# A change to a kernel

A Trainium2 kernel in raw Bass. Each change is traced through the code before it is run; then its result is given, and at the end why.

## The inputs

From the reference program:

~~~python
kernel_name = 'mk_macaron_d1_jaxref_r8_4b6b0a'
~~~

The reference program's inputs, by name, type and shape:

~~~text
L0_attn_x: float32 [1, 2048, 256]
L0_attn_w_project: float32 [768, 256]
L0_attn_w_out: float32 [256, 256]
L0_ffn_gate_W_packed: int32 [2048, 128]
L0_ffn_gate_scales: float32 [2048, 8]
L0_ffn_up_W_packed: int32 [2048, 128]
L0_ffn_up_scales: float32 [2048, 8]
L0_ffn_down_W_packed: int32 [256, 1024]
L0_ffn_down_scales: float32 [256, 64]
~~~

## The kernel

This version passes the check below. Parts that the changes do not touch are left out, as marked.

~~~python
import concourse.bass as bass
from concourse import mybir
from contextlib import ExitStack
def macaron_block(nc, x, w_project, w_out, gate_packed, gate_scales, up_packed, up_scales,
                  down_packed, down_scales, out):
    f32, f16, i32 = mybir.dt.float32, mybir.dt.float16, mybir.dt.int32
    ALU, ACT, AX = mybir.AluOpType, mybir.ActivationFunctionType, mybir.AxisListType
    P = 128
    T, D = x.shape[1], x.shape[2]
    F = gate_packed.shape[0]
    BLK = D // gate_scales.shape[1]
    HEADS, HD = 16, D // 16
    TT = T // P
    CT = 512
    NCH = T // CT
    TPC = CT // P
    NT = F // P
    KT = D // P
    NJ = NT // 2
    EPS = 1e-5
    GH = 4
    NG = HEADS // GH
    NPAIR = HEADS // 2
    BIG = 30000.0
    MSCALE = 256.0
    MSCALE_PAIR = 0x5C005C00
    EXP_SCALE = float(HD) ** -0.5
    X_POW, W_POW, P_POW, V_POW = 11, 12, 14, 6
    I_POW = -8
    FP4_POW = 14
    ctx = ExitStack()
    with ctx:
        def sb(name, shape, dt):
            return ctx.enter_context(nc.sbuf_tensor(name, shape, dt))
        def sem(name):
            return ctx.enter_context(nc.semaphore(name))
        xres = sb("xres", [P, TT * D], f32)
        yn = sb("yn", [P, TPC, D], f32)
        xT = sb("xT", [P, 2, 2, KT, CT], f16)
        wg = sb("wg", [P, 2, KT, F], f16)
        wu = sb("wu", [P, 2, KT, F], f16)
        wd = sb("wd", [P, NT, 2 * D], f16)
        wp = sb("wp", [P, 2, KT, 3 * D], f16)
        wo = sb("wo", [P, KT, 2 * D], f16)
        v1 = sb("v1", [P, TT, HEADS, HD + 1], f32)
        ident = sb("ident", [P, P], f32)
        big_id = sb("big_id", [P, P], f16)
        tri_a = sb("tri_a", [P, P], f16)
        tri_b = sb("tri_b", [P, P], f16)
        zero_rows = sb("zero_rows", [2, P], f16)
        sg = sb("sg", [P, NT, D // BLK], f32)
        su = sb("su", [P, NT, D // BLK], f32)
        sd = sb("sd", [P, KT, F // BLK], f32)
        amax = sb("amax", [P, 5], f32)
        amax_all = sb("amax_all", [P, 5], f32)
        pow_r = sb("pow_r", [P, 5], f32)
        pow_i = sb("pow_i", [P, 5], f32)
        mul_w = sb("mul_w", [P, 5], f32)
        gelu_in = sb("gelu_in", [P, 1], f32)
        kappa = sb("kappa", [P, 1], f32)
        s_down = sb("s_down", [P, 1], f32)
        s_qk = sb("s_qk", [P, 1], f32)
        s_out = sb("s_out", [P, 1], f32)
        tmp1 = sb("tmp1", [P, 1], f32)
        stats = sb("stats", [P, TPC, 6], f32)
        mv = sb("mv", [P, TPC, 2], f32)
        neg_mean = sb("neg_mean", [P, TPC], f32)
        rstd = sb("rstd", [P, TPC], f32)
        minus_half = sb("minus_half", [P, TPC], f32)
        half_sum = sb("half_sum", [P, 2, D], f32)
        m_part = sb("m_part", [P, 2, 2, 16], f32)
        m_split = sb("m_split", [P, 2, 2, 2, 8], f16)
        m_rows = sb("m_rows", [32, 2, P], f16)
        ident16 = sb("ident16", [P, P], f16)
        att = sb("att", [P, 2, D], f32)
        attT = sb("attT", [P, 2, 2, KT, P], f16)
        recip = sb("recip", [P, 2, HEADS], f32)
        oT = sb("oT", [P, NG, CT], f32)
        qreg = sb("qreg", [P, 2, 2, NPAIR, CT], f16)
        kreg = sb("kreg", [P, NPAIR, T], f16)
        wreg = sb("wreg", [P, 8, CT], f32)
        qflat = qreg[:, :, :, :, :].rearrange("p c h a t -> p (c h a t)")
        inter = qflat.rearrange("p (s n t) -> p s n t", s=2, n=NT)
        kflat = kreg[:, :, :].rearrange("p a t -> p (a t)").bitcast(i32)
        gate_nat, up_nat, down_nat = (kflat[:, k * 2048:(k + 1) * 2048] for k in range(3))
        proj_nat = kflat[:, 6144:6144 + 1536].bitcast(f32)
        out_nat = kflat[:, 7680:8192].bitcast(f32)
        code_pair = [[oT[:, 2 * k + m, :].bitcast(i32) for m in range(2)] for k in range(2)]
        v_flat = v1[:, :, :, :].rearrange("p a h e -> p (a h e)")
        vals = [v_flat[:, 1024 * k:1024 * (k + 1)] for k in range(4)]
        gelu_ring = wreg[:, 0:3, :]
        prod_ring = wreg[:, 3:6, :]
        qk_flat = wreg[:, :, :].bitcast(f16).rearrange("p a b -> p (a b)")\
            .rearrange("p (r s m t) -> p r s m t", r=2, s=2, m=4)
        qk_dram = nc.dram_tensor("qk_split", [2, 4, P, T], f16, kind="Internal").ap()
        ps = ctx.enter_context(nc.psum_tensor("ps", [P, 8 * 512], f32))
        def bank(b, n=512, at=0):
            return ps[:, 512 * b + at:512 * b + at + n]
        s_scales, s_packed = sem("scales_in"), [sem(f"packed_in{k}") for k in range(3)]
        s_proj_in, s_out_in = sem("proj_in"), sem("w_out_in")
        s_x = [sem(f"x_in{k}") for k in range(NCH)]
        s_const = sem("constants")
        s_pool = sem("pool_step")
        s_dve = sem("dve_step")
        s_amax, s_amax_all = sem("amax"), sem("amax_all")
        s_scaled = sem("scales_scaled")
        s_code = sem("codes_decoded")
        s_vals = sem("weights_decoded")
        s_wt = sem("weights_transposed")
        s_wh, s_wl = sem("weights_high"), sem("weights_low")
        s_stats, s_yn = sem("stats_ready"), sem("normalised")
        s_xt, s_xh, s_xl = sem("x_transposed"), sem("xT_high"), sem("xT_low")
        s_gate, s_up = sem("gate_products"), sem("up_products")
        s_gelu, s_prod = sem("gelu_done"), sem("product_done")
        s_ihigh, s_inter = sem("inter_high"), sem("inter_ready")
        s_down_done, s_half, s_resid = sem("down_products"), sem("residual_half"), sem("residual_done")
        s_qk_ps, s_v_ps = sem("qk_products"), sem("v_products")
        s_qkh, s_qkl, s_v = sem("qk_high"), sem("qk_low"), sem("v_ready")
        s_qk_out, s_ones = sem("qk_in_dram"), sem("key_ones")
        s_kstack = [sem(f"key_stacks_in{k}") for k in range(NCH)]
        s_qstack = [sem(f"query_stacks_in{k}") for k in range(NCH)]
        s_qzero = sem("query_stacks_zeroed")
        s_slot, s_slot_read = sem("slot_written"), sem("slot_read")
        s_mneg = sem("maxima_ready")
        s_mdma = [sem("max_rows_in0"), sem("max_rows_in1")]
        s_score, s_p, s_pv, s_o = sem("scores"), sem("probs"), sem("pv_done"), sem("o_read")
        s_store = sem("stored")
        block = ctx.enter_context(nc.Block())
        NPIECE = 4
        pieces = [(m, q) for q in range(NPIECE) for m in range(2)] + [(2, q) for q in range(NPIECE)]
        groups = [(("gate", "up", "down")[m], 2 * q + a) for m, q in pieces for a in range(2)] + \
                 [("proj", j) for j in range(3)] + [("out", 0)]
        W_BANKS = 2
        FIRST_PIECES = 2
        behind = [[] for _ in range(NT)]
        for p, n in zip(range(FIRST_PIECES, 3 * NPIECE), (0, 1, 3, 4, 6, 8, 9, 10, 11, 12)):
            behind[n] += [2 * p, 2 * p + 1]
        behind[13] += [6 * NPIECE, 6 * NPIECE + 1]
        behind[14] += [6 * NPIECE + 2, 6 * NPIECE + 3]
        POWER_TILE, PROJ_TILE = 3, 6
        DECODE_AHEAD = 4
        LEAD = 1700
        steps = [(NG * c + g, c, g, j) for c in range(NCH) for g in range(NG) for j in range(TPC * (c + 1))]
        first_step = {}
        for t, (n, _, _, _) in enumerate(steps):
            first_step.setdefault(n, t)
        NGRP = NG * NCH
        def max_units(c, g):
            units = []
            for q in range(TPC):
                i = TPC * c + q
                n = P * (i + 1)
                if n <= 512:
                    for h in (0, 2):
                        units.append(([(h, i, 0, n), (h + 1, i, 0, n)], n, (0, q, h, 2)))
                else:
                    for h in range(GH):
                        units.append(([(h, i, 0, min(n, 1024))], min(n, 1024), (0, q, h, 1)))
                    if n > 1536:
                        for h in range(GH):
                            units.append(([(h, i, 1024, n)], n - 1024, (1, q, h, 1)))
                    elif n > 1024:
                        for h in (0, 2):
                            units.append(([(h, i, 1024, n), (h + 1, i, 1024, n)], n - 1024, (1, q, h, 2)))
            return units
        def columns(unit):
            return sum(k1 - k0 for _, _, k0, k1 in unit[2][0]) + 128
        def step_columns(t):
            _, c, _, j = steps[max(t, 0)]
            return min(CT, P * (TPC * (c + 1) - j)) + 128
        plan = {t: [] for t in range(-1, len(steps) + 1)}
        for n in range(NGRP):
            c, g = n // NG, n % NG
            units = [("unit", n, u) for u in max_units(c, g)]
            start, end = (end if n else 0), first_step[n]
            while sum(step_columns(k) for k in range(end, first_step[n])) < LEAD:
                end -= 1
            todo, done, t = sum(columns(u) for u in units), 0, start
            room = [step_columns(k) for k in range(start, end)]
            for u in units:
                while n and t < end - 1 and sum(room[:t + 1 - start]) * todo <= done * sum(room):
                    t += 1
                plan[max(t, -1) if n else -1].append(u)
                done += columns(u)
            plan[max(end - 1, -1)].append(("negate", n, None))
            plan[max(end, 0) if n else -1].append(("rows", n, None))
        first = plan[-1].index(("negate", 0, None))
        own_units, later = plan[-1][:first], [u for u in plan[-1][first + 1:] if u != ("rows", 0, None)]
        early = [own_units[2 * m:2 * m + 2] for m in range(4)]
        early[3].append(("negate", 0, None))
        early += [[("rows", 0, None)]] + [[] for _ in range(TPC - 1)]
        for k, u in enumerate(later):
            early[4 + TPC * k // len(later)].append(u)
        plan[-1] = [u for stage in early for u in stage]
        for c in range(NCH):
            for q in range(TPC):
                i = TPC * c + q
                for stage, kind in enumerate(("o", "split", "project")):
                    if c < NCH - 1:
                        plan[first_step[NG * (c + 1)] + 2 + q + stage].append((kind, i, None))
        for k in range(TPC + 2):
            for stage, kind in ((2, "project"), (1, "split"), (0, "o")):
                if 0 <= k - stage < TPC:
                    plan[len(steps)].append((kind, TPC * (NCH - 1) + k - stage, None))
        LN_STEP = first_step[NG + 1] + 1
        plan[LN_STEP].append(("statistics", 2 * NCH, None))
        plan[LN_STEP + 3].append(("transpose", 2 * NCH, None))
        in_slots = [(kind, n) for t in sorted(plan) for kind, n, _ in plan[t] if kind not in ("negate", "statistics")]
        place = {item: k + 1 for k, item in enumerate(in_slots) if item[0] != "unit"}
        score_bank, last_in_bank, user = [], [], {}
        for b in range(GH * len(steps)):
            k = b - GH * first_step[NGRP - 1]
            score_bank.append(b % 3 if k < 0 else (0, 1, 2, 4, 5, 6, 7)[k % 7])
            last_in_bank.append(user.get(score_bank[b]))
            user[score_bank[b]] = b
        @block.sync
        def _(sp):
# ... lines 218 to 221 left out
            sp.dma_start(sd[:, :, :], down_scales.rearrange("(k p) b -> p k b", p=P)).then_inc(s_scales, 16)
            for k, (dst, src) in enumerate(((gate_nat, gate_packed), (up_nat, up_packed))):
                sp.dma_start(dst.rearrange("p (j r) -> p j r", j=NJ),
                             src.rearrange("(j p two) c -> p j (two c)", p=P, two=2)).then_inc(s_packed[k], 16)
# ... lines 226 to 231 left out
            def stack_source(c, m0, half, part):
                return qk_dram[part, m0:m0 + 2, :, CT * c:CT * (c + 1)]\
                    .rearrange("m (p a d) t -> a d (m p) t", a=2, d=HD)[half]
            def load_keys(c, which):
                for k in which:
                    half, row = k // 3, k % 3
                    r = 64 * half + HD * row
                    sp.dma_start(kreg[r:r + HD, :, CT * c:CT * (c + 1)],
                                 stack_source(c, 2, half, (0, 0, 1)[row])).then_inc(s_kstack[c], 16)
            def load_queries(c):
                if c >= 2:
                    sp.wait_ge(s_score, GH * first_step[NG * (c - 1)])
                for half in range(2):
                    for row in range(3):
                        r = 64 * half + HD * row
                        sp.dma_start(qreg[r:r + HD, c % 2, half, :, :],
                                     stack_source(c, 0, half, (0, 1, 0)[row])).then_inc(s_qstack[c], 16)
                    if c >= 2:
                        r = 64 * half + 3 * HD
                        sp.dma_start(qreg[r:r + 2, c % 2, half, :, :].rearrange("r a (q t) -> r (a q) t", t=P),
                                     zero_rows[:, :].unsqueeze(1).to_broadcast([2, NPAIR * TPC, P]))\
                          .then_inc(s_qstack[c], 16)
            sp.wait_ge(s_ones, 1)
            for c in range(NCH):
                cols = slice(CT * c, CT * (c + 1))
                sp.wait_ge(s_qkl, 4 * c + 4)
                sp.dma_start(qk_dram[:, :, :, cols].rearrange("s m p t -> p s m t"),
# ... lines 259 to 266 left out
            for n in range(NGRP):
                c, g = n // NG, n % NG
                sp.wait_ge(s_slot_read, place['rows', n])
                for a in range(2):
                    r = 64 * a + 3 * HD
                    dst = qreg[r:r + 2, c % 2, a, 2 * g:2 * g + 2, :].rearrange("r a t -> r (a t)")
                    sp.dma_start(dst.rearrange("r (k q) -> r k q", q=P),
                                 m_rows[16 * a:16 * a + 16, n % 2, :]).then_inc(s_mdma[n % 2], 16)
# ... lines 275 to 278 left out
            for c in range(NCH):
                sp.wait_ge(s_resid, 1 + TPC * (NCH + c + 1))
                sp.dma_start(out[0, CT * c:CT * (c + 1), :].rearrange("(n p) d -> p n d", p=P),
                             xres[:, TPC * D * c:TPC * D * (c + 1)].rearrange("p (n d) -> p n d", d=D))\
                  .then_inc(s_store, 16)
            sp.wait_ge(s_store, 16 * NCH)
        def normalise(pool, own, job, chunk):
            pool.wait_ge(s_stats, job + 1)
            own(pool.tensor_scalar(neg_mean[:, :], mv[:, :, 0], -1.0, None, ALU.mult))
            own(pool.tensor_scalar(rstd[:, :], mv[:, :, 1], EPS, 2.0 ** (-2 * X_POW), ALU.add, ALU.mult))
            own(pool.tensor_tensor(rstd[:, :], rstd[:, :], minus_half[:, :], ALU.pow))
            if job:
                pool.wait_ge(s_xt, job)
            for n in range(TPC):
                last = pool.tensor_scalar(yn[:, n, :], xres[:, D * (TPC * chunk + n):D * (TPC * chunk + n + 1)],
                                          neg_mean[:, n:n + 1], rstd[:, n:n + 1], ALU.add, ALU.mult)
            last.then_inc(s_yn, 1)
        @block.gpsimd
        def _(pool):
            step = [0]
            def own(ins):
                ins.then_inc(s_pool, 1)
                step[0] += 1
                pool.wait_ge(s_pool, step[0])
            own(pool.memset(ident[:, :], 0.0))
            pool.affine_select(out=ident[:, :], in_=ident[:, :], compare_op=ALU.not_equal, fill=1.0,
                               base=0, pattern=[[-1, P]], channel_multiplier=1).then_inc(s_const, 1)
            own(pool.memset(minus_half[:, :], -0.5))
            own(pool.memset(ident16[:, :], 0.0))
            own(pool.affine_select(out=ident16[:, :], in_=ident16[:, :], compare_op=ALU.not_equal, fill=1.0,
                                   base=0, pattern=[[-1, P]], channel_multiplier=1))
            def all_reduce(k, cols):
                pool.wait_ge(s_amax, k)
                pool.partition_all_reduce(amax_all[:, cols], amax[:, cols], P, bass.bass_isa.ReduceOp.max)\
                    .then_inc(s_amax_all, 1)
            all_reduce(1, slice(0, 3))
            pool.wait_ge(s_scaled, 1)
            def decoded(n):
                m, q = pieces[n]
                pool.wait_ge(s_code, n + 1)
                if n >= 4:
                    pool.wait_ge(s_wt, 2 * (n - 4) + 2)
                rows = 4 if m < 2 else KT
                codes = [c.bitcast(f16).rearrange("p (r j two) -> p r j two", r=rows, two=2)[:, :, :, 1]
                         for c in code_pair[n % 2]]
                scales = (sg[:, 4 * q:4 * q + 4, :], su[:, 4 * q:4 * q + 4, :], sd[:, :, 16 * q:16 * q + 16])[m]
                for k in range(2):
                    dst = vals[n % 4].rearrange("p (r k j) -> p r k j", r=rows, k=2)[:, :, k, :]\
                        .rearrange("p r (b e) -> p r b e", e=BLK // 2)
                    last = pool.tensor_tensor(
                        dst, codes[k].rearrange("p r (b e) -> p r b e", e=BLK // 2),
                        scales.unsqueeze(3).to_broadcast(list(dst.shape)), ALU.mult)
                last.then_inc(s_vals, 1)
            for n in range(6):
                decoded(n)
                if n == 1:
                    normalise(pool, own, 0, 0)
            for n in range(NT):
                pool.wait_ge(s_ihigh, n + 1)
                pool.tensor_tensor(inter[:, 1, n, :], prod_ring[:, n % 3, :], inter[:, 0, n, :],
                                   ALU.subtract).then_inc(s_inter, 1)
                if behind[n] and behind[n][0] // 2 + DECODE_AHEAD < 3 * NPIECE:
                    decoded(behind[n][0] // 2 + DECODE_AHEAD)
                if n == POWER_TILE - 1:
                    all_reduce(2, slice(3, 5))
                if n == PROJ_TILE:
                    pool.wait_ge(s_scaled, 2)
                    pool.tensor_scalar(proj_nat, proj_nat, mul_w[:, 3:4], None, ALU.mult)
                    pool.tensor_scalar(out_nat, out_nat, mul_w[:, 4:5], None, ALU.mult).then_inc(s_scaled, 1)
                if n == 12:
                    normalise(pool, own, 1, 1)
            pool.memset(tri_a[:, :], -BIG)
            pool.memset(tri_b[:, :], -BIG)
            pool.memset(zero_rows[:, :], 0.0)
            own(pool.memset(big_id[:, :], 0.0))
            pool.affine_select(out=big_id[:, :], in_=big_id[:, :], compare_op=ALU.not_equal, fill=BIG,
                               base=0, pattern=[[-1, P]], channel_multiplier=1)
            pool.affine_select(out=tri_a[:, :], in_=tri_a[:, :], compare_op=ALU.is_gt, fill=0.0,
                               base=0, pattern=[[-1, P]], channel_multiplier=1)
            last = pool.affine_select(out=tri_b[:, :], in_=tri_b[:, :], compare_op=ALU.is_gt, fill=0.0,
                                      base=0, pattern=[[1, P]], channel_multiplier=-1)
            last.then_inc(s_const, 1)
            pool.wait_ge(s_const, 2)
            pool.wait_ge(s_wt, len(groups))
            pool.memset(v1[:, :, :, :], 1.0)
            pool.memset(kflat, MSCALE_PAIR).then_inc(s_ones, 1)
            pool.wait_ge(s_ones, 1)
            for job in range(2, 3 * NCH):
                normalise(pool, own, job, job % NCH)
                if job == NCH + 1:
                    pool.wait_ge(s_down_done, 1 + TPC * NCH)
                    pool.memset(qflat.bitcast(i32), 0).then_inc(s_qzero, 1)
                    pool.wait_ge(s_qzero, 1)
        def w_bank(k):
            return bank(4 + k % W_BANKS)
        def group_banks(k):
            kind, j = groups[k]
            src = w_bank(k).rearrange("p (k n) -> p k n", k=KT)
            if kind in ("gate", "up", "proj"):
                w = {"gate": wg, "up": wu, "proj": wp}[kind]
                return src, [w[:, s, :, 256 * j:256 * j + 256] for s in range(2)]
            w, a = (wd, 2 * j) if kind == "down" else (wo, 0)
            return src, [w[:, a:a + 2, D * s:D * s + D] for s in range(2)]
        def down_bank(n):
            return bank(4 + n % 2)
        XT_BANKS = ps[:, 6 * 512:8 * 512].rearrange("p (k t) -> p k t", k=KT)
        def copy_o(act, n, t):
            c, g = n // NG, n % NG
            if c and g == 0:
                act.wait_ge(s_slot, place["o", TPC * c - 1])
            act.wait_ge(s_pv, t)
            act.activation(oT[:, g, :], bank(3), ACT.Copy).then_inc(s_o, 1)
        @block.scalar
        def _(act):
            for k in range(NCH):
                if k == 1:
                    act.wait_ge(s_packed[1], 16)
                act.dma_start(xres[:, TPC * D * k:TPC * D * (k + 1)].rearrange("p (n d) -> p n d", d=D),
                              x[0, CT * k:CT * (k + 1), :].rearrange("(n p) d -> p n d", p=P)).then_inc(s_x[k], 16)
            act.sem_inc(s_gelu, 1)
            def weights_high(k):
                src, (high, _) = group_banks(k)
                act.wait_ge(s_wt, k + 1)
                act.activation(high, src, ACT.Copy).then_inc(s_wh, 1)
            def x_high(job, buf=0):
                act.wait_ge(s_xt, job + 1)
                act.activation(xT[:, buf, 0, :, :], XT_BANKS, ACT.Copy).then_inc(s_xh, 1)
            def ffn_chunk(cc, job, first=False):
                for n in range(NT):
                    act.wait_ge(s_gate, cc * NT + (n + 1))
                    act.wait_ge(s_prod, cc * NT + (1 if n < 3 else n - 1))
                    act.activation(gelu_ring[:, n % 3, :], bank(n % 2), ACT.Gelu_apprx_tanh,
                                   scale=gelu_in[:, 0:1]).then_inc(s_gelu, 1)
                    for k in behind[n] if first else ():
                        weights_high(k)
                if job is not None:
                    x_high(job)
            for k in range(2 * FIRST_PIECES):
                weights_high(k)
                if k == 3:
                    x_high(0)
            ffn_chunk(0, 1, first=True)
            with act.Fori(1, NCH - 1) as c:
                ffn_chunk(c, c + 1)
# ... lines 423 to 437 left out
            act.wait_ge(s_qk_out, 16 * NCH)
            for t, (n, c, g, j) in enumerate(steps):
                if n and t == first_step[n]:
                    read_o = (n - 1, t)
                else:
                    read_o = None
                q0 = max(0, P * (j - TPC * c))
                for h in range(GH):
                    b = GH * t + h
                    act.wait_ge(s_score, b + 1)
                    if b >= 8:
                        act.wait_ge(s_pv, (b - 8) // GH + 1)
                    act.activation(wreg[:, b % 8, 0:CT - q0], bank(score_bank[b], CT - q0), ACT.Exp,
                                   scale=EXP_SCALE).then_inc(s_p, 1)
                if read_o is not None:
                    copy_o(act, *read_o)
            copy_o(act, NGRP - 1, len(steps))
            ffn_chunk(NCH, 2 * NCH + 1)
            with act.Fori(1, NCH - 1) as c:
# ... lines 457 to 459 left out
        def _(dve):
            step = [0]
            def own(ins):
                ins.then_inc(s_dve, 1)
                step[0] += 1
                dve.wait_ge(s_dve, step[0])
            dve.sem_inc(s_prod, 1)
            dve.sem_inc(s_resid, 1)
            dve.wait_ge(s_scales, 48)
            for k, s in enumerate((sg, su, sd)):
                last = dve.tensor_reduce(amax[:, k:k + 1], s[:, :, :].rearrange("p a b -> p (a b)"), AX.X,
                                         ALU.max, apply_absolute_value=True)
            last.then_inc(s_amax, 1)
            def statistics(chunk, n):
                dve.bn_stats(stats[:, n, :], xres[:, bass.ds(chunk * (TPC * D) + n * D, D)]).then_inc(s_dve, 1)
            def aggregate():
                for n in range(TPC):
                    last = dve.bn_aggr(mv[:, n, :], stats[:, n, :])
                last.then_inc(s_stats, 1)
            def weights_low(k):
                src, (high, low) = group_banks(k)
                dve.wait_ge(s_wh, k + 1)
                dve.tensor_tensor(low, src, high, ALU.subtract).then_inc(s_wl, 1)
            def decode(n):
# ... lines 484 to 487 left out
                if m < 2:
                    w = nat[:, 512 * q:512 * q + 512]
                else:
                    w = nat.rearrange("p (k c) -> p k c", k=KT)[:, :, 256 * q:256 * q + 256]
                def like(t):
                    return t if m < 2 else t.rearrange("p (k c) -> p k c", k=KT)
                if n >= 2:
                    dve.wait_ge(s_vals, n - 1)
# ... lines 496 to 504 left out
            def powers(cols, power):
                r, i = pow_r[:, cols], pow_i[:, cols]
                own(dve.tensor_scalar(r, amax_all[:, cols], 2.0 ** -60, None, ALU.max))
                own(dve.tensor_scalar(r.bitcast(i32), r.bitcast(i32), 0x7F800000, None, ALU.bitwise_and))
                own(dve.tensor_scalar(i.bitcast(i32), r.bitcast(i32), -1.0, float(254 << 23), ALU.mult, ALU.add))
                own(dve.tensor_scalar(mul_w[:, cols], i, 2.0 ** power, None, ALU.mult))
            dve.wait_ge(s_amax_all, 1)
            powers(slice(0, 3), W_POW + FP4_POW)
            for k, s in enumerate((sg, su, sd)):
                last = dve.tensor_scalar(s[:, :, :], s[:, :, :], mul_w[:, k:k + 1], None, ALU.mult)
            last.then_inc(s_scaled, 1)
# ... lines 516 to 528 left out
            def projections_powers():
                dve.wait_ge(s_amax_all, 2)
                powers(slice(3, 5), P_POW)
                dve.tensor_scalar(s_qk[:, :], pow_r[:, 3:4], 2.0 ** (-X_POW - P_POW), None, ALU.mult)
                dve.tensor_scalar(s_out[:, :], pow_r[:, 3:4], pow_r[:, 4:5], 2.0 ** (-V_POW - P_POW),
                                  ALU.mult, ALU.mult).then_inc(s_scaled, 1)
            def x_low(job, buf=0):
                dve.wait_ge(s_xh, job + 1)
                dve.tensor_tensor(xT[:, buf, 1, :, :], XT_BANKS, xT[:, buf, 0, :, :], ALU.subtract).then_inc(s_xl, 1)
            FFN_STEPS = TPC
            def ffn_chunk(cc, c, job, chunk, base=None, first=False, rest=()):
                def low(n):
                    if first:
                        return
                    dve.wait_ge(s_ihigh, cc * NT + (n + 1))
                    dve.tensor_tensor(inter[:, 1, n, :], prod_ring[:, n % 3, :], inter[:, 0, n, :],
                                      ALU.subtract).then_inc(s_inter, 1)
                dve.wait_ge(s_down_done, cc * TPC + 1)
                for n in range(NT):
# ... lines 548 to 551 left out
                    dve.scalar_tensor_tensor(out=prod_ring[:, n % 3, :], in0=bank(2 + n % 2),
                                             scalar=kappa[:, 0:1], in1=gelu_ring[:, n % 3, :],
                                             op0=ALU.mult, op1=ALU.mult).then_inc(s_prod, 1)
                    if job is not None and n == 4 + TPC:
                        dve.wait_ge(s_dve, step[0] if base is None else base + TPC)
                    if n:
                        low(n - 1)
                    dve.wait_ge(s_prod, cc * NT + (n + 2))
                    dve.tensor_copy(inter[:, 0, n, :], prod_ring[:, n % 3, :]).then_inc(s_ihigh, 1)
                    if job is not None and 4 <= n < 4 + TPC:
                        if n == 4:
                            dve.wait_ge(s_yn, job)
                        statistics(chunk, n - 4)
                        if base is None:
                            step[0] += 1
                    if job is not None and n == 4 + TPC:
                        aggregate()
                    for u in rest[n:n + 1]:
# ... lines 570 to 577 left out
                low(NT - 1)
                if job is not None:
                    x_low(job)
                for n in range(TPC):
                    dve.wait_ge(s_down_done, cc * TPC + (n + 2))
# ... lines 583 to 598 left out
            dve.wait_ge(s_proj_in, 16)
            dve.tensor_reduce(amax[:, 3:4], proj_nat, AX.X, ALU.max, apply_absolute_value=True)
            dve.wait_ge(s_out_in, 16)
            dve.tensor_reduce(amax[:, 4:5], out_nat, AX.X, ALU.max,
                              apply_absolute_value=True).then_inc(s_amax, 1)
            decode(5)
            for k in range(1, NCH):
# ... lines 606 to 613 left out
            def maxima(kind, n, unit):
# ... lines 615 to 663 left out
                elif kind == "rows":
                    if n >= 2:
                        dve.wait_ge(s_mdma[r], 16 * 2 * (n // 2))
                    dve.tensor_copy(m_rows[:, r, :], ps[0:32, 512 * at:512 * at + P // 2].bitcast(f16))\
                       .then_inc(s_slot_read, 1)
                else:
                    _, width, (part, q, h, cnt) = unit
                    if cnt == 2:
                        src = ps[:, 512 * at:512 * at + 1024].rearrange("p (a n) -> p a n", a=2)[:, :, 0:width]
                    else:
                        src = ps[:, 512 * at:512 * at + width].rearrange("p (a n) -> p a n", a=1)
                    col = 8 * (h % 2) + TPC * (h // 2) + q
# ... lines 676 to 701 left out
            dve.memset(bank(3), 0.0).then_inc(s_o, 1)
            for t in range(len(steps)):
                for u in plan[t]:
                    maxima(*u)
            dve.wait_ge(s_slot_read, len(in_slots) - len(plan[len(steps)]))
            ffn_chunk(NCH, 0, 2 * NCH + 1, 1, rest=plan[len(steps)])
            dve.wait_ge(s_slot_read, len(in_slots))
            with dve.Fori(1, NCH - 1) as c:
                ffn_chunk(c + NCH, c, c + (2 * NCH + 1), c + 1, (c - 1) * FFN_STEPS + step[0])
            ffn_chunk(2 * NCH - 1, NCH - 1, None, None, None)
        @block.tensor
        def _(pe):
            pe.sem_inc(s_down_done, 1)
            pe.wait_ge(s_const, 1)
            def transpose_weights(k):
                kind, j = groups[k]
                dst = w_bank(k)
                if kind in ("gate", "up", "down"):
                    n = k // 2
                    pe.wait_ge(s_vals, n + 1)
                else:
                    pe.wait_ge(s_scaled, 3)
                if k >= W_BANKS:
                    pe.wait_ge(s_wl, k - W_BANKS + 1)
                for a in range(2):
                    for kt in range(KT):
# ... lines 728 to 733 left out
                        elif kind == "proj":
                            v = proj_nat.rearrange("p (m j k) -> p m j k", m=6, k=2)
                            src, at = v[:, 2 * j + a, :, kt], D * kt + P * a
                        else:
                            v = out_nat.rearrange("p (m k j) -> p m k j", m=2, k=2)
                            src, at = v[:, a, kt, :], D * kt + P * a
                        last = pe.transpose(dst[:, at:at + P], src, ident[:, :])
                last.then_inc(s_wt, 1)
            def transpose_x(job):
                pe.wait_ge(s_yn, job + 1)
                for n in range(TPC):
                    v = yn[:, n, :].rearrange("p (j k) -> p j k", k=KT)
                    for kt in range(KT):
                        last = pe.transpose(XT_BANKS[:, kt, P * n:P * n + P], v[:, :, kt], ident[:, :])
                last.then_inc(s_xt, 1)
            def three_passes(dst, w, cols, buf=0):
                for kt in range(KT):
                    pe.matmul(dst, w[:, 0, kt, cols], xT[:, buf, 0, kt, :], start=(kt == 0), stop=False)
                    pe.matmul(dst, w[:, 0, kt, cols], xT[:, buf, 1, kt, :], start=False, stop=False)
                    last = pe.matmul(dst, w[:, 1, kt, cols], xT[:, buf, 0, kt, :], start=False, stop=(kt == KT - 1))
                return last
            def ffn_chunk(cc, job_here, job, first=False, rest=()):
                pe.wait_ge(s_xl, job_here + 1)
                for n in range(NT):
                    cols = slice(P * n, P * n + P)
                    if first:
                        pe.wait_ge(s_wl, groups.index(("up", n // 2)) + 1)
                    pe.wait_ge(s_gelu, cc * NT + (1 if n < 2 else n))
                    three_passes(bank(n % 2), wg, cols).then_inc(s_gate, 1)
                    pe.wait_ge(s_prod, cc * NT + (1 if n < 2 else n))
                    three_passes(bank(2 + n % 2), wu, cols).then_inc(s_up, 1)
                    for k in behind[n] if first else ():
                        transpose_weights(k)
                    for u in rest[n:n + 1]:
                        planned(*u)
                if rest:
                    pe.wait_ge(s_slot_read, len(in_slots))
                if job is not None:
                    transpose_x(job)
                if first:
                    pe.wait_ge(s_wl, len(groups))
                for m in range(TPC):
                    pe.wait_ge(s_resid, cc * TPC + (1 if m < 2 else m))
                    tok = slice(P * m, P * m + P)
                    for n in range(NT):
# ... lines 779 to 784 left out
            for k in range(2 * FIRST_PIECES):
                transpose_weights(k)
                if k == 3:
                    transpose_x(0)
            ffn_chunk(0, 0, 1, first=True)
            with pe.Fori(1, NCH - 1) as c:
                ffn_chunk(c, c, c + 1)
            ffn_chunk(NCH - 1, NCH - 1, NCH)
            slot = [0]
            def planned(kind, n, unit):
# ... lines 795 to 815 left out
                elif kind == "transpose":
                    pe.wait_ge(s_yn, n + 1)
                    for m in range(TPC):
                        v = yn[:, m, :].rearrange("p (j k) -> p j k", k=KT)
                        for kt in range(KT):
                            last = pe.transpose(bank(at + kt, P, P * m), v[:, :, kt], ident[:, :])
                elif kind == "rows":
                    pe.wait_ge(s_mneg, n + 1)
                    last = pe.transpose(ps[0:32, 512 * at:512 * at + P // 2].bitcast(f16),
                                        m_split[:, n % 2, :, :, :].rearrange("p a s k -> p (a s k)"), ident16[:, :])
                else:
                    if g == 0 and unit[2][1:3] == (0, 0) and unit[2][0] == 0:
                        pe.wait_ge(s_kstack[c], 16 * 6)
                        pe.wait_ge(s_qstack[c], 16 * (6 if c < 2 else 8))
                    for k, (h, i, k0, k1) in enumerate(unit[0]):
                        pair = 2 * g + h // 2
                        for m in range(k0, k1, 512):
                            w = min(512, k1 - m)
                            dst = bank(at + k + (m - k0) // 512, w)
                            diag = P * i - m
                            q0 = P * (i - TPC * c)
                            last = pe.matmul(dst, qreg[:, c % 2, h % 2, pair, q0:q0 + P], kreg[:, pair, m:m + w],
                                             start=True, stop=not 0 <= diag < w)
                            if 0 <= diag < w:
                                last = masked(dst[:, diag:diag + P], tri_a)
                last.then_inc(s_slot, 1)
                slot[0] += 1
            def masked(dst, tri):
                return pe.matmul(dst, tri[:, :], big_id[:, :], start=False, stop=True)
            def scores(t, h):
                n, c, g, j = steps[t]
                b = GH * t + h
                if last_in_bank[b] is not None:
                    pe.wait_ge(s_p, last_in_bank[b] + 1)
                elif score_bank[b] > 3:
                    pe.wait_ge(s_slot_read, len(in_slots) - len(plan[len(steps)]))
                pair = 2 * g + h // 2
                q0 = max(0, P * (j - TPC * c))
                dst = bank(score_bank[b], CT - q0)
                diag = j >= TPC * c
                last = pe.matmul(dst, kreg[:, pair, P * j:P * j + P], qreg[:, c % 2, h % 2, pair, q0:CT],
                                 start=True, stop=not diag)
                if diag:
                    last = masked(dst[:, 0:P], tri_b)
                last.then_inc(s_score, 1)
            def weighted_values(t):
                n, c, g, j = steps[t]
                q0 = max(0, P * (j - TPC * c))
                if j == 0:
                    pe.wait_ge(s_o, n + 1)
                for h in range(GH):
                    b = GH * t + h
                    pe.wait_ge(s_p, b + 1)
                    last = pe.matmul(bank(3, CT - q0, q0)[32 * h:32 * h + HD + 1, :], v1[:, j, GH * g + h, :],
                                     wreg[:, b % 8, 0:CT - q0], start=(j == 0), stop=(j == TPC * (c + 1) - 1))
                last.then_inc(s_pv, 1)
            for c in range(NCH):
                pe.wait_ge(s_xl, NCH + c + 1)
                if c == NCH - 1:
                    pe.wait_ge(s_const, 2)
                    pe.wait_ge(s_resid, 1 + TPC * NCH)
                for m in range(4):
                    if 4 * c + m >= 2:
                        pe.wait_ge(s_qkl, 4 * c + m - 1)
                    three_passes(bank(m % 2), wp, slice(P * m, P * m + P), c % 2).then_inc(s_qk_ps, 1)
                    if c == NCH - 1:
                        for u in early[m]:
                            planned(*u)
                if c < NCH - 1:
                    transpose_x(NCH + c + 1)
                for n in range(TPC):
                    if TPC * c + n >= 2:
                        pe.wait_ge(s_v, TPC * c + n - 1)
                    dst, tok = bank(2 + n % 2, D), slice(P * n, P * n + P)
                    for kt in range(KT):
                        cols = slice(2 * D, 3 * D)
                        pe.matmul(dst, xT[:, c % 2, 0, kt, tok], wp[:, 0, kt, cols], start=(kt == 0), stop=False)
                        pe.matmul(dst, xT[:, c % 2, 0, kt, tok], wp[:, 1, kt, cols], start=False, stop=False)
                        last = pe.matmul(dst, xT[:, c % 2, 1, kt, tok], wp[:, 0, kt, cols], start=False,
                                         stop=(kt == KT - 1))
                    last.then_inc(s_v_ps, 1)
                    if c == NCH - 1:
                        for u in early[4 + n]:
                            planned(*u)
            pe.wait_ge(s_qkl, 4 * NCH)
            pe.wait_ge(s_v, TT)
            for t in range(len(steps)):
                if t == first_step[steps[t][0]]:
                    n = steps[t][0]
                    pe.wait_ge(s_mdma[n % 2], 16 * 2 * (n // 2 + 1))
                parts = [lambda: (scores(t, 0), scores(t, 1)), lambda: scores(t, 2), lambda: scores(t, 3)]
                if t:
                    parts.insert(2, lambda: weighted_values(t - 1))
                for k, part in enumerate(parts):
                    part()
                    for u in plan[t][len(plan[t]) * k // len(parts):len(plan[t]) * (k + 1) // len(parts)]:
                        planned(*u)
            weighted_values(len(steps) - 1)
            pe.wait_ge(s_p, GH * len(steps))
            pe.wait_ge(s_o, 1 + NGRP)
            ffn_chunk(NCH, 2 * NCH, 2 * NCH + 1, rest=plan[len(steps)])
            with pe.Fori(1, NCH - 1) as c:
                ffn_chunk(c + NCH, c + 2 * NCH, c + (2 * NCH + 1))
            ffn_chunk(2 * NCH - 1, 3 * NCH - 1, None)
_INS = ["L0_attn_x", "L0_attn_w_project", "L0_attn_w_out", "L0_ffn_gate_W_packed", "L0_ffn_gate_scales",
        "L0_ffn_up_W_packed", "L0_ffn_up_scales", "L0_ffn_down_W_packed", "L0_ffn_down_scales"]
def kernel(**inputs):
# ... lines 923 to 928 left out
    for name in _INS:
        a = _np.ascontiguousarray(inputs[name])
        arrays[f"in_{name}"] = a
        args.append(nc.dram_tensor(f"in_{name}", a.shape, _mybir.dt.from_np(a.dtype), kind="ExternalInput").ap())
    shape = inputs["L0_attn_x"].shape
    args.append(nc.dram_tensor("out_x", shape, _mybir.dt.float32, kind="ExternalOutput").ap())
# ... lines 935 to 938 left out
~~~

## The check

Each version is built for the chip and then run in the instruction-level simulator with its race detector on. The run must end, and the outputs must be finite and agree with the reference within bounds. A version can fail by a data race, a semaphore race, a deadlock, NaN or inf, wrong values, a read of memory that it has not written, or a refusal by the build. The simulator fills memory that was never written with NaN and refuses most reads of bytes that still belong to an earlier tile.

## Change 1, to the kernel above

~~~diff
--- before.py
+++ after.py
@@ -46,7 +46,6 @@
         ident = sb("ident", [P, P], f32)
         big_id = sb("big_id", [P, P], f16)
         tri_a = sb("tri_a", [P, P], f16)
-        tri_b = sb("tri_b", [P, P], f16)
         zero_rows = sb("zero_rows", [2, P], f16)
         sg = sb("sg", [P, NT, D // BLK], f32)
         su = sb("su", [P, NT, D // BLK], f32)
@@ -123,6 +122,7 @@
         s_slot, s_slot_read = sem("slot_written"), sem("slot_read")
         s_mneg = sem("maxima_ready")
         s_mdma = [sem("max_rows_in0"), sem("max_rows_in1")]
+        s_cut = sem("diagonal_probs_cut")
         s_score, s_p, s_pv, s_o = sem("scores"), sem("probs"), sem("pv_done"), sem("o_read")
         s_store = sem("stored")
         block = ctx.enter_context(nc.Block())
@@ -348,27 +348,35 @@
                 if n == 12:
                     normalise(pool, own, 1, 1)
             pool.memset(tri_a[:, :], -BIG)
-            pool.memset(tri_b[:, :], -BIG)
             pool.memset(zero_rows[:, :], 0.0)
             own(pool.memset(big_id[:, :], 0.0))
             pool.affine_select(out=big_id[:, :], in_=big_id[:, :], compare_op=ALU.not_equal, fill=BIG,
                                base=0, pattern=[[-1, P]], channel_multiplier=1)
             pool.affine_select(out=tri_a[:, :], in_=tri_a[:, :], compare_op=ALU.is_gt, fill=0.0,
-                               base=0, pattern=[[-1, P]], channel_multiplier=1)
-            last = pool.affine_select(out=tri_b[:, :], in_=tri_b[:, :], compare_op=ALU.is_gt, fill=0.0,
-                                      base=0, pattern=[[1, P]], channel_multiplier=-1)
-            last.then_inc(s_const, 1)
+                               base=0, pattern=[[-1, P]], channel_multiplier=1).then_inc(s_const, 1)
             pool.wait_ge(s_const, 2)
             pool.wait_ge(s_wt, len(groups))
             pool.memset(v1[:, :, :, :], 1.0)
             pool.memset(kflat, MSCALE_PAIR).then_inc(s_ones, 1)
             pool.wait_ge(s_ones, 1)
+            def cut(ts):
+                for t in ts:
+                    _, c, _, j = steps[t]
+                    for b in range(GH * t, GH * t + GH) if j >= TPC * c else ():
+                        p_diag = wreg[:, b % 8, 0:P]
+                        pool.wait_ge(s_p, b + 1)
+                        pool.affine_select(out=p_diag, in_=p_diag, compare_op=ALU.is_ge, fill=0.0, base=0,
+                                           pattern=[[1, P]], channel_multiplier=-1).then_inc(s_cut, 1)
             for job in range(2, 3 * NCH):
+                if job == 2 * NCH:
+                    cut(range(LN_STEP + 1))
                 normalise(pool, own, job, job % NCH)
                 if job == NCH + 1:
                     pool.wait_ge(s_down_done, 1 + TPC * NCH)
                     pool.memset(qflat.bitcast(i32), 0).then_inc(s_qzero, 1)
                     pool.wait_ge(s_qzero, 1)
+                if job == 2 * NCH:
+                    cut(range(LN_STEP + 1, len(steps)))
         def w_bank(k):
             return bank(4 + k % W_BANKS)
         def group_banks(k):
@@ -852,12 +860,8 @@
                 pair = 2 * g + h // 2
                 q0 = max(0, P * (j - TPC * c))
                 dst = bank(score_bank[b], CT - q0)
-                diag = j >= TPC * c
-                last = pe.matmul(dst, kreg[:, pair, P * j:P * j + P], qreg[:, c % 2, h % 2, pair, q0:CT],
-                                 start=True, stop=not diag)
-                if diag:
-                    last = masked(dst[:, 0:P], tri_b)
-                last.then_inc(s_score, 1)
+                pe.matmul(dst, kreg[:, pair, P * j:P * j + P], qreg[:, c % 2, h % 2, pair, q0:CT],
+                          start=True, stop=True).then_inc(s_score, 1)
             def weighted_values(t):
                 n, c, g, j = steps[t]
                 q0 = max(0, P * (j - TPC * c))
@@ -865,7 +869,10 @@
                     pe.wait_ge(s_o, n + 1)
                 for h in range(GH):
                     b = GH * t + h
-                    pe.wait_ge(s_p, b + 1)
+                    if j >= TPC * c:
+                        pe.wait_ge(s_cut, GH * sum(k >= TPC * a for _, a, _, k in steps[:t]) + h + 1)
+                    else:
+                        pe.wait_ge(s_p, b + 1)
                     last = pe.matmul(bank(3, CT - q0, q0)[32 * h:32 * h + HD + 1, :], v1[:, j, GH * g + h, :],
                                      wreg[:, b % 8, 0:CT - q0], start=(j == 0), stop=(j == TPC * (c + 1) - 1))
                 last.then_inc(s_pv, 1)
~~~

### Trace

1. The hunks, in order.
   - Hunk 1 drops the SBUF tensor `tri_b` ([128,128] f16).
   - Hunk 2 adds the semaphore `s_cut`.
   - Hunk 3 (Pool) drops the memset and `affine_select` of `tri_b`, and moves the second `s_const` increment onto the `tri_a` select. It adds `cut(ts)`, which zeroes part of `wreg[:, b % 8, 0:P]` after `s_p`. `cut` is called before and after `normalise` of job `2 * NCH`.
   - Hunk 4 (PE) makes `scores` a single matmul with no mask.
   - Hunk 5 (PE) makes `weighted_values` wait on `s_cut` for diagonal steps and on `s_p` otherwise.

2. Sizes. `vals` needs 4096 columns of `v1`, `HD + 1` wide over 16 heads. KT banks of 512 at `XT_BANKS` give KT = 2, so D = 256 and HD = 16. `kflat` is cut up to column 8192 of i32, so NPAIR*T/2 = 8192 and T = 2048. Then TT = 16, NCH = 4, TPC = 4, NG = 4. The steps number 16+32+48+64 = 160. `first_step[5]` = 16+8 = 24, so `LN_STEP` = 25.

3. Constants. Does anything still need `tri_b`? Its printed uses were the Pool set-up and `scores`, and both are gone; `masked` in the printed part of `planned` takes `tri_a`. Part of `planned` is left out and is not guessed at.
   The second `s_const` increment now sits on the `tri_a` select, the last select issued. The memsets of `tri_a`, `zero_rows` and `big_id` are covered by `own(pool.memset(big_id...))`, so each select reads finished bytes. Does `s_const >= 2` cover the `big_id` select ahead of it? The PSUM page of the Trainium skill says that GpSimdE's queue is strict FIFO, and each Q7 core takes its share of `big_id` before its share of `tri_a`. An instruction completes only when all eight cores have signalled, so the count of 2 implies `big_id` too. The count still ends at 2: one from `ident`, one from `tri_a`.

4. Mask direction. The old term was `tri_b.T @ big_id`, so out[key m, query n] = BIG * tri_b[n, m]. `tri_b[p, i]` kept -BIG where i - p > 0, so keys later than the query were masked.
   The new select has partition = key and free = query. It keeps where query - key >= 0 and otherwise fills 0.0. The diagonal stays in both versions, so the cut is the same set.
   Column offset: a diagonal step has q0 = P*(j - 4c), and the exponential is written to `wreg[:, b % 8, 0:CT - q0]`, so columns 0..127 are queries q0..q0+127 against key tile j. At j = 4c+3, q0 = 384 and exactly 128 columns exist. The cut lands on the diagonal tile.

5. Can the unmasked exponent do harm before it is cut? Rows of `qreg`/`kreg` subtract a maximum taken under the `tri_a` mask, so a future key may exceed it and exp may be above 1. The factor is `EXP_SCALE` = 0.25; overflow needs a raw excess of about 350. q and k come from normalised x, HD is 16, and the drawn weights are not printed. With ordinary initial weights the excess is tens. A small uncertainty stays because the inputs are unseen, but nothing printed points to overflow.
   The denominator comes from the ones column of `v1` in the same matmul, after the cut, so numerator and denominator agree.

6. Operand legality. `affine_select` on Pool works on `wreg`, which is SBUF f32, in place over 128 partitions. Pool never touches PSUM here. Output equals input element by element, and each core stays on its own 16 partitions. The same in-place form is used on `ident`.

7. Ordering around one slot. The writer is ACT's exp, `.then_inc(s_p, 1)`; Pool does `pool.wait_ge(s_p, b + 1)` and then the select, which increments `s_cut`; PE waits on `s_cut` and reads; the last head's matmul increments `s_pv`; ACT's exp of b+8 waits `s_pv >= (b-8)//GH + 1` in its own terms, which is step t's product. So the write, cut, read and rewrite form a closed chain.
   After attention, `gelu_ring` lies in slots 0–2. ACT reaches it after `copy_o(act, NGRP - 1, len(steps))`, which waits `s_pv >= 160`, so all cuts precede it. `prod_ring` follows PE's up products, issued after those same cuts.

8. Counts of `s_cut`. Pool emits four increments per diagonal step in order of t.
   - t = 0: waits are 1, 2, 3, 4.
   - t = 15: 15 diagonal steps before, waits 61..64.
   - t = 20 (c = 1, j = 4): 16 before, waits 65..68. Steps 16–19 wait on `s_p` instead of `s_cut` (step 16's also on `s_o`).
   - t = 159: 64 diagonal steps in all, 63 before, so head 3 waits for 256, the total emitted.
   Only Pool increments `s_cut`, one at a time in FIFO order, so a count cannot be met by a later head.

9. Does Pool's order deadlock with `normalise` of job 8? `cut(range(26))` covers diagonal steps 0–15 and 20–23; 24 and 25 are not diagonal. Pool then waits for `s_stats` 9, produced by "statistics" in `plan[25]`, and for `s_xt >= 8`, from transposes of the projection phase. PE first needs job 8's result at "transpose" in `plan[28]`.
   Before that PE runs products of steps 24–27, with j = 0..3 in c = 1, none diagonal, so none needs a late cut. DVE reaches `plan[25]` from PE's slots up to step 25. `weighted_values(28)`, the first late cut, belongs to step 29, after the transpose. The cycle does not form; the left-out part of `maxima` is not guessed at.

10. The rest of Pool's order. Jobs 2–7 finish on projection-phase signals, before the first cut is needed. `own` keeps its own `s_pool` count, and `cut` does not touch it. Job 9 comes after `cut(range(26, 160))`; its statistics are made in DVE's `ffn_chunk` after attention, so the cuts ahead of it wait for nothing it supplies.

11. PE and ACT loop. Step t issues scores of t, then the product of t-1 before `scores(t, 3)`. The product of t-1 needs cuts of t-1, which need exps of t-1, which need `s_pv` of t-3. All are earlier, so it advances. The product at j = 0 also waits `s_o`, and ACT's `copy_o` needs only `s_pv >= t`, the products through t-1.
   Reuse of a score's bank by a later score waits `s_p`, since only ACT reads the scores; Pool's cut works in SBUF, so the bank is free at `s_p`. The single matmul with `start=True, stop=True` writes every column that exp reads.

12. Space falls by 256 bytes per partition, and one semaphore is added, well inside 256.

13. Weighing. The riskiest access is Pool's in-place write of `wreg` between ACT and PE. It is closed by `pool.wait_ge(s_p, b + 1)`, the `s_cut` wait in `weighted_values`, and ACT's `s_pv` wait. The Pool placement around job 8 is closed by steps 24–27 being off the diagonal. Remaining doubt is overflow from unseen weights and the left-out lines. The forecast is a pass.

Verdict before the run: it passes the check (chance of passing: 88 in 100).

### Result

The version passed the check. It also gave the right result on a Trainium2 chip.

## Why change 1 passed

A near version deadlocked:

~~~text
DeadlockException: Deadlock detected!
simulate(): machine quiescent with 48 timeline(s) still parked — deadlock:
  core 0 I-115: parked on SemWait { wait: SyncWait { sync_type: semaphore, id: 152, ant_name: Some("slot_read"), wait_mode: sem_ge_imm, wait_value: Some(27), wait_reg: None }, receive_overhead_ns: 0 }
  core 0 I-1302: parked on SemWait { wait: SyncWait { sync_type: semaphore, id: 157, ant_name: Some("scores"), wait_mode: sem_ge_imm, wait_value: Some(8), wait_reg: None }, receive_overhead_ns: 8 }
[cut]
~~~

From that version to this one:

~~~diff
--- before.py
+++ after.py
@@ -360,5 +360,15 @@
             pool.memset(kflat, MSCALE_PAIR).then_inc(s_ones, 1)
             pool.wait_ge(s_ones, 1)
+            def cut(ts):
+                for t in ts:
+                    _, c, _, j = steps[t]
+                    for b in range(GH * t, GH * t + GH) if j >= TPC * c else ():
+                        p_diag = wreg[:, b % 8, 0:P]
+                        pool.wait_ge(s_p, b + 1)
+                        pool.affine_select(out=p_diag, in_=p_diag, compare_op=ALU.is_ge, fill=0.0, base=0,
+                                           pattern=[[1, P]], channel_multiplier=-1).then_inc(s_cut, 1)
             for job in range(2, 3 * NCH):
+                if job == 2 * NCH:
+                    cut(range(LN_STEP + 1))
                 normalise(pool, own, job, job % NCH)
                 if job == NCH + 1:
@@ -367,12 +377,5 @@
                     pool.wait_ge(s_qzero, 1)
                 if job == 2 * NCH:
-                    for t, (_, c, _, j) in enumerate(steps):
-                        if j >= TPC * c:
-                            for h in range(GH):
-                                b = GH * t + h
-                                p_diag = wreg[:, b % 8, 0:P]
-                                pool.wait_ge(s_p, b + 1)
-                                pool.affine_select(out=p_diag, in_=p_diag, compare_op=ALU.is_ge, fill=0.0, base=0,
-                                                   pattern=[[1, P]], channel_multiplier=-1).then_inc(s_cut, 1)
+                    cut(range(LN_STEP + 1, len(steps)))
         def w_bank(k):
             return bank(4 + k % W_BANKS)
~~~

The easiest place to break is Pool's queue around job 8. `normalise` first waits on `s_stats`, and job 8's statistics sit in `plan[LN_STEP]`, inside attention. The line that keeps it right is `cut(range(LN_STEP + 1))`, placed before that `normalise`.

With `LN_STEP` = 25 it cuts diagonal steps 0–15 and 20–23. Job 8's transpose stands at step 28. Products of steps 24–27 have j = 0..3 and wait on `s_p` instead of `s_cut` (step 24's also on `s_o`), while step 28's product, the first to need a later cut, is issued in step 29.

The near version put every cut after `normalise` of job 8. Pool then waits for statistics from step 25, while `weighted_values(0)` waits for `s_cut` 1. PE issues that product in step 1 before `scores(1, 3)`, so seven score increments exist. That fits the parked wait for `scores` 8, likely ACT's exponential of b = 7. The `slot_read` 27 wait is likely the sync queue's, for maxima rows that PE no longer produces.

The rule comes from the code: Pool runs its stream in order, so a cut queued behind a wait cannot release the work that the wait needs. The message reports the deadlock; its two printed waits are held up by the cycle, which itself is read from the code.

The trace in hindsight. The forecast was right. Step 9 decided it, following job 8's statistics, its transpose and the first late cut; steps 8 and 11 supplied the matching counts and product order.

Step 10 is false in "Jobs 2–7 finish on projection-phase signals". The `s_xt` counts that jobs 2–5 wait for come from transposes of jobs 1–4, all made in the first FFN's chunks; only jobs 6 and 7 wait for projection-phase transposes. All still precede the first cut, so its conclusion stands.

Step 11 is false in "ACT's `copy_o` needs only `s_pv >= t`". For groups 4, 8 and 12 (`c and g == 0`) it also waits for `s_slot` at `place["o", TPC * c - 1]`. Those slots are planned at steps 21, 53 and 101, before the copies at steps 24, 60 and 112, so the loop still advances.

Step 5's "tens" was a guess about unseen weights; the passing simulator and chip results settle the overflow doubt for these inputs. Steps 3 and 9 marked left-out parts of `planned` and `maxima`, and the result leaves no fault there.

To carry over. When masking moves onto an engine whose in-order queue also does other jobs, check for every wait in that queue whether its producer needs an output queued behind the wait, and compare the step numbers on both sides of the split.
